# Transformer decoder layer with self-attention, cross-attention and mixture-of-experts feed-forward

A Trainium2 kernel in raw Bass, and a series of changes to it. Each change is traced through the code, then its result is given.

The kernel runs a decoder layer as a sequence of stages, among them self projection, self-attention, query projection, cross-attention and experts. Each printed stage opens its own `nc.Block()`, in which the sync, tensor, scalar, GpSimd and vector engines each run their own program. Queries and keys are split into three bf16 parts, and those parts, paired for six products by `K_PART` and `Q_PART`, are stored to DRAM as stacked rows for the score products. In the projection stages the 2048 tokens are handled as `NC` pieces of `CK` columns: a matmul fills a PSUM bank, the vector engine forms the full value, and the parts are peeled off by a copy, a subtract, a copy and a subtract. Counting semaphores such as `first`, `rest_s`, `second` and `third` order these steps between engines, and `store_parts` waits for the counts of `first`, `second` and `third` before it stores the parts of each half.

## The inputs

The reference program's inputs, by name, type and shape:

~~~text
x: float32 [8, 256, 128]
ctx_1024: float32 [8, 1601, 128]
fside_BxS2_0: float32 [8, 1601]
L0_attn_WQ_w: float32 [128, 128]
L0_attn_WQ_b: float32 [128]
L0_attn_WK_w: float32 [128, 128]
L0_attn_WK_b: float32 [128]
L0_attn_WV_w: float32 [128, 128]
L0_attn_WV_b: float32 [128]
L0_attn_Wo_w: float32 [128, 128]
L0_attn_Wo_b: float32 [128]
L0_xattn_wq: float32 [128, 128]
L0_xattn_bq: float32 [128]
L0_xattn_wk: float32 [128, 128]
L0_xattn_bk: float32 [128]
L0_xattn_wv: float32 [128, 128]
L0_xattn_bv: float32 [128]
L0_xattn_wo: float32 [128, 128]
L0_xattn_bo: float32 [128]
L0_ffn_gate_w: float32 [8, 128]
L0_ffn_w_gate: float32 [8, 128, 256]
L0_ffn_w_up: float32 [8, 128, 256]
L0_ffn_w_down: float32 [8, 256, 128]
~~~

## The kernel

This version passes the check below. Parts that the changes do not touch are left out, as marked.

~~~python
from contextlib import ExitStack
import numpy as np
import concourse.bass as bass
from concourse import mybir
F32 = mybir.dt.float32
BF16 = mybir.dt.bfloat16
ALU = mybir.AluOpType
ACT = mybir.ActivationFunctionType
AX = mybir.AxisListType
B, T, D, H = 8, 256, 128, 16
DK = D // H
S2 = 1601
E, F = 8, 256
N = B * T
P = 128
NT = N // P
TT = T // P
EPS = 1e-5
SCALE = DK ** -0.5
MASKED = -1e30
G = 4
GJ = 2 * G
KT = -(-S2 // P)
LAST = S2 - (KT - 1) * P
CH = 4
CW = [S2 // CH + (i < S2 % CH) for i in range(CH)]
CO = [sum(CW[:i]) for i in range(CH)]
VW = DK + 1
K_PART = [1, 2, 1, 2, 1, 3]
Q_PART = [1, 1, 2, 2, 3, 1]
NPROD = len(K_PART)
PROWS = NPROD * DK
MP = 3
KROWS = MP + PROWS
LOG_SHIFT = 20
CK = 512
NC = N // CK
CT = CK // P
def sems(nc, ctx, names):
    return [ctx.enter_context(nc.semaphore(n)) for n in names.split()]
class Context:
    STORES = NPROD + 1
    LOG_STEPS = 6
    def __init__(self, nc, ctx):
        def sb(name, shape, dt=F32):
            return ctx.enter_context(nc.sbuf_tensor("c_" + name, shape, dt))
# ... lines 47 to 101 left out
    def vector_keys(self, dve, filled, drained, use, bank, c, b, first):
        if c == 0 and not first:
            dve.wait_ge(self.second, b)
        dve.wait_ge(filled, use + 1)
        dve.tensor_scalar(self.keys[:, CO[c]:CO[c] + CW[c]], bank[:, 0:CW[c]], self.bk[:], None, ALU.add)\
# ... lines 107 to 122 left out
    def scalar_first(self, act, i, half, keys_drained, drained):
        act.wait_ge(drained, keys_drained)
        act.wait_ge(self.stored[i], 16 * self.STORES * (half + 1))
        act.copy(self.kp[i][0][:], self.keys[:]).then_inc(self.first, 1)
    def scalar_second(self, act, i, b):
        act.wait_ge(self.rested, b + 1)
        act.copy(self.kp[i][1][:], self.rest[:]).then_inc(self.second, 1)
    def pool_rest(self, pool, i, b, first):
        pool.wait_ge(self.first, b + 1)
        if not first:
            pool.wait_ge(self.third, b)
        pool.tensor_tensor(self.rest[:], self.keys[:], self.kp[i][0][:], ALU.subtract)\
           .then_inc(self.rested, 1)
    def pool_third(self, pool, i, b):
        pool.wait_ge(self.second, b + 1)
        pool.tensor_tensor(self.kp[i][2][:], self.rest[:], self.kp[i][1][:], ALU.subtract)\
           .then_inc(self.third, 1)
    def scalar_log(self, act):
        act.wait_ge(self.fw_in, 16)
# ... lines 142 to 144 left out
    def pool_log(self, pool):
# ... lines 146 to 151 left out
        pool.wait_ge(self.log_steps, 3)
        pool.tensor_tensor(self.lrest[:], self.lw[:], self.lp[0][:], ALU.subtract).then_inc(self.log_steps, 1)
        pool.wait_ge(self.log_steps, 5)
        pool.tensor_tensor(self.lp[2][:], self.lrest[:], self.lp[1][:], ALU.subtract)\
            .then_inc(self.log_steps, 1)
    def scalar_log_part(self, act, j):
        act.wait_ge(self.log_steps, 2 + 2 * j)
        act.copy(self.lp[j][:], (self.lrest if j else self.lw)[:]).then_inc(self.log_steps, 1)
class Stacks:
    def __init__(self, nc, ctx, tag, slots, keys, queries):
        self.kb = [ctx.enter_context(nc.sbuf_tensor(f"{tag}_k{i}", keys, BF16)) for i in range(slots)]
        self.qb = [ctx.enter_context(nc.sbuf_tensor(f"{tag}_q{i}", queries, BF16)) for i in range(slots)]
        self.stored = sems(nc, ctx, f"{tag}_half_stored0 {tag}_half_stored1")
        self.filled = ctx.enter_context(nc.semaphore(f"{tag}_filled"))
        self.fills = 2 * slots
    def fill(self, pool, slots):
        for i in slots:
            pool.memset(self.kb[i][:], 1.0).then_inc(self.filled, 1)
            pool.memset(self.qb[i][:], 0.0).then_inc(self.filled, 1)
def store_parts(sp, dst, part, parts, ready, half, stored):
    o = slice(half * N // 2, (half + 1) * N // 2)
    for r in sorted(range(NPROD), key=lambda r: parts[r]):
        sem, value = ready[parts[r] - 1]
        sp.wait_ge(sem, value)
        sp.dma_start(dst[:, DK * r:DK * (r + 1), :, o].rearrange("c r n t -> c (r n) t"),
                     part[parts[r] - 1][:, o]).then_inc(stored[half], 16)
class Norm:
    def __init__(self, nc, ctx, tag):
        self.st = ctx.enter_context(nc.sbuf_tensor(tag + "stats", [P, NT, 6], F32))
        self.mv = ctx.enter_context(nc.sbuf_tensor(tag + "meanvar", [P, NT, 2], F32))
        self.rs = ctx.enter_context(nc.sbuf_tensor(tag + "rstd", [P, NT, 2], F32))
        self.eps = ctx.enter_context(nc.sbuf_tensor(tag + "eps", [P, 1], F32))
        self.stats, self.rooted, self.ready, self.turned, self.out = sems(
            nc, ctx, " ".join(tag + n for n in "stats_s rooted_s ready_s turned_s out_s".split()))
def norm_vector(dve, nm, x, xn):
# ... lines 187 to 195 left out
    for t in range(NT):
        dve.tensor_scalar(xn[:, t, :], x[:, t, :], nm.mv[:, t, 0:1], nm.rs[:, t, 1:2],
                          ALU.subtract, ALU.mult).then_inc(nm.ready, 1)
def norm_scalar_root(act, nm):
    act.wait_ge(nm.stats, 1 + 2 * NT)
    act.activation(nm.rs[:, :, 0], nm.mv[:, :, 1], ACT.Sqrt, bias=nm.eps[:]).then_inc(nm.rooted, 1)
def norm_scalar_out(act, nm, bank2, xnT, c):
    act.wait_ge(nm.turned, c + 1)
    act.copy(xnT[:, c * CK:(c + 1) * CK], bank2[c % 2]).then_inc(nm.out, 1)
def norm_tensor(pe, nm, xn, ident, bank2, c):
    pe.wait_ge(nm.ready, CT * (c + 1))
# ... lines 207 to 211 left out
def self_projection_stage(nc, io, scr, banks, x, xn, xnT, v_all, bo, U, stacks, ident, identb, context):
    with ExitStack() as ctx:
        def sb(name, shape, dt=F32):
            return ctx.enter_context(nc.sbuf_tensor("p_" + name, shape, dt))
# ... lines 216 to 227 left out
        NW = 4 * 3 + 3
        PC = 5
        with nc.Block() as block:
            @block.sync
            def _(sp):
                sp.dma_start(x[:], io["x"].rearrange("(t p) d -> p t d", p=P)).then_inc(x_in, 16)
                sp.dma_start(context.lw[:], io["weights"]).then_inc(context.fw_in, 16)
                sp.dma_start(ident[:], io["ident"]).then_inc(cst_in, 16)
                for n in names:
                    sp.dma_start(w[n][:], io["w_" + n]).then_inc(w_in, 16)
                    sp.dma_start(bias[n][:], io["b_" + n]).then_inc(w_in, 16)
                    sp.dma_start(rot[n][:], io["rot_" + n]).then_inc(w_in, 16)
                sp.dma_start(wv[:], io["swv"]).then_inc(w_in, 16)
                sp.dma_start(bv[:], io["sbv"]).then_inc(w_in, 16)
                sp.dma_start(bo[:], io["sbo"]).then_inc(w_in, 16)
                context.load_first(sp, io)
                for half in range(2):
                    ready = [(sem, 2 * NC // 2 * (half + 1)) for sem in (first, second, third)]
                    store_parts(sp, scr["qs_self"], part[0], Q_PART, ready, half, stacks.stored)
                    store_parts(sp, scr["ks_self"], part[1], K_PART, ready, half, stacks.stored)
                for half in range(2):
                    sp.wait_ge(stacks.stored[half], 16 * 2 * NPROD)
            @block.tensor
            def _(pe):
                pe.wait_ge(cst_in, 16)
                for c in range(NC):
                    norm_tensor(pe, nm, xn, ident, banks[5:7], c)
                    if c == 0:
                        pe.wait_ge(w_in, 16 * NW)
                    pe.wait_ge(nm.out, c + 1)
                    for i, n in enumerate(names):
                        if c:
                            pe.wait_ge(drained, PC * (c - 1) + i + 1)
                        pe.matmul(banks[i], w[n][:], xnT[:, c * CK:(c + 1) * CK],
                                  start=True, stop=True).then_inc(proj, 1)
                    if c:
                        pe.wait_ge(drained, PC * c)
                    for t in range(CT):
                        mm = pe.matmul(banks[4][:, t * D:(t + 1) * D],
                                       xnT[:, c * CK + t * P:c * CK + (t + 1) * P], wv[:],
                                       start=True, stop=True)
                    mm.then_inc(proj, 1)
            @block.scalar
            def _(act):
                context.scalar_log(act)
                norm_scalar_root(act, nm)
                norm_scalar_out(act, nm, banks[5:7], xnT, 0)
                for c in range(NC):
                    if c + 1 < NC:
                        norm_scalar_out(act, nm, banks[5:7], xnT, c + 1)
                    o = slice(c * CK, (c + 1) * CK)
                    for i in range(2):
                        act.wait_ge(whole, 2 * c + i + 1)
                        act.copy(part[i][0][:, o], turned[i][0][:]).then_inc(first, 1)
                    if c == 0:
                        context.scalar_log_part(act, 0)
                    for i in range(2):
                        act.wait_ge(rest_s, 2 * c + i + 1)
                        act.copy(part[i][1][:, o], rest[i][:]).then_inc(second, 1)
                    if c == 0:
                        context.scalar_log_part(act, 1)
            @block.gpsimd
            def _(pool):
                pool.memset(v_all[:], 1.0).then_inc(ones_set, 1)
                stacks.fill(pool, range(2))
                context.pool_log(pool)
                for c in range(NC):
                    for i in range(2):
                        pool.wait_ge(second, 2 * c + i + 1)
                        pool.tensor_tensor(part[i][2][:, c * CK:(c + 1) * CK], rest[i][:],
                                           part[i][1][:, c * CK:(c + 1) * CK], ALU.subtract)\
                            .then_inc(third, 1)
            @block.vector
            def _(dve):
                dve.memset(U, 0.0)
                dve.wait_ge(x_in, 16)
                norm_vector(dve, nm, x, xn)
                dve.wait_ge(cst_in, 16)
                dve.tensor_copy(identb[:], ident[:])
                dve.wait_ge(w_in, 16 * NW)
                dve.wait_ge(ones_set, 1)
                steps = 0
                for c in range(NC):
                    o = slice(c * CK, (c + 1) * CK)
                    for i in range(2):
                        if c:
                            dve.wait_ge(rest_s, 2 * (c - 1) + i + 1)
                        for s in range(2):
                            n = names[2 * i + s]
                            dve.wait_ge(proj, PC * c + 2 * i + s + 1)
                            dve.scalar_tensor_tensor(
                                out=turned[i][s][:].rearrange("p (b t) -> p b t", t=T),
                                in0=banks[2 * i + s].rearrange("p (b t) -> p b t", t=T),
                                scalar=bias[n][:],
                                in1=rot[n][:].unsqueeze(1).broadcast_to([P, CK // T, T]),
                                op0=ALU.add, op1=ALU.mult).then_inc(drained, 1)
                        dve.wait_ge(drained, PC * c + 2 * i + 2)
                        dve.tensor_tensor(turned[i][0][:], turned[i][0][:], turned[i][1][:], ALU.add)\
                           .then_inc(whole, 1)
                    dve.wait_ge(proj, PC * c + 5)
                    dve.tensor_tensor(
                        v_all[:, CT * c:CT * (c + 1), :, 0:DK],
                        banks[4].rearrange("p (t h d) -> p t h d", t=CT, h=H),
                        bv[:].rearrange("p (h d) -> p h d", h=H).unsqueeze(1)
                        .broadcast_to([P, CT, H, DK]), ALU.add).then_inc(drained, 1)
                    for i in range(2):
                        dve.wait_ge(first, 2 * c + i + 1)
                        if c:
                            dve.wait_ge(third, 2 * (c - 1) + i + 1)
                        dve.tensor_tensor(rest[i][:], turned[i][0][:], part[i][0][:, o], ALU.subtract)\
                           .then_inc(rest_s, 1)
def tensor_sums(pe, filled, evac, drained, use, bank, u, groups, ident):
    pe.wait_ge(evac, groups)
    pe.wait_ge(drained, use - 2)
    for t in range(TT):
        mm = pe.transpose(bank[:, t * P:(t + 1) * P], u[:, t * P:(t + 1) * P], ident[:])
    mm.then_inc(filled, 1)
def tensor_turn(pe, filled, drained, use, last_sums, tiles, bank, y, ident):
    pe.wait_ge(drained, last_sums + 1)
    pe.wait_ge(drained, use - 2)
    for n, t in enumerate(tiles):
        mm = pe.transpose(bank[:, n * P:(n + 1) * P], y[:, t, :], ident[:])
    mm.then_inc(filled, 1)
def tensor_output(pe, filled, drained, use, turned, tiles, bank, yT, wo):
    pe.wait_ge(drained, turned + 1)
    pe.wait_ge(drained, use - 2)
    for n, t in enumerate(tiles):
        mm = pe.matmul(bank[:, n * D:(n + 1) * D], yT[:, t, :], wo[:], start=True, stop=True)
    mm.then_inc(filled, 1)
def vector_sums(dve, filled, normed, drained, use, group, g, bank, rec, y):
# ... lines 358 to 361 left out
    dve.tensor_tensor(y[:, :, 4 * DK * g:4 * DK * (g + 1)].rearrange("p q (h d) -> p q h d", h=4),
                      sums[:, :, :, 0:DK], rec[:].unsqueeze(3).broadcast_to([P, TT, 4, DK]),
                      ALU.mult).then_inc(drained, 1)
def vector_turn(dve, filled, drained, use, tiles, bank, yT):
    dve.wait_ge(filled, use + 1)
# ... lines 367 to 375 left out
SU = 2 * G
SA = 12
SRING = SA + 1 + G + 2 + 2 * CH
# ... lines 379 to 404 left out
def self_attention_stage(nc, io, scr, ring, S4, U, x, v_all, bo, stacks, next_stacks, ident, identb, context):
    with ExitStack() as ctx:
        def sb(name, shape, dt=F32):
            return ctx.enter_context(nc.sbuf_tensor("s_" + name, shape, dt))
# ... lines 409 to 427 left out
        S = S4.rearrange("p (u c w) -> p u c w", u=2, c=2)
        MC = 2 * GJ * MP
        NL = 3
        def base(b, first):
            return SA + 1 if first else (b - 1) * SRING + SA + 1 + SRING - 3
        AFTER = base(B - 1, False) + SRING - SA - 1
        with nc.Block() as block:
            @block.sync
            def _(sp):
                sp.dma_start(mask32[:], io["masks"]).then_inc(w_in, 16)
                def load(b, s):
                    toks = slice(b * T, (b + 1) * T) if isinstance(b, int) else bass.ds(b * T, T)
                    sp.dma_start(kb[s][0:2 * PROWS, :, :],
                                 scr["ks_self"][:, :, :, toks].rearrange("c r n t -> (c r) n t"))\
                      .then_inc(load_in[s], 16)
                    for par in range(2):
                        sp.dma_start(qb[s][PROWS * par:PROWS * (par + 1), par, :, :],
                                     scr["qs_self"][par, :, :, toks]).then_inc(load_in[s], 16)
                    vsrc = v_all[:, TT * b:TT * (b + 1)] if isinstance(b, int) else \
                        v_all[:, bass.ds(b * TT, TT)]
# ... lines 448 to 484 left out
            def _(pe):
                pe.wait_ge(set_up, 3)
                def scores_rows(use, r, s, a, wait):
                    par, qt, gj, cnt = self_banks()[a]
                    if wait:
# ... lines 490 to 500 left out
                def turn_maxima(use, r, nsplit):
                    pe.wait_ge(msplit, nsplit)
                    pe.wait_ge(drained, use - 2)
                    pe.transpose(ring[r][:].bitcast(BF16)[0:2 * MC, 0:P],
                                 mparts[:].rearrange("p c m n -> p (c m n)"), identb[:])\
                      .then_inc(filled, 1)
                def values(n, u, s, gn):
# ... lines 508 to 518 left out
                    mm.then_inc(valued, 1)
                pe.wait_ge(load_in[0], 16 * NL)
                for a in range(SA):
                    scores_rows(a, a % 3, 0, a, a >= 3)
                turn_maxima(SA, SA % 3, 4)
                def batch(b, s, half, first, last):
                    n0, rb = b * SU, (SA + 1 if first else SA + 1 + SRING - 3)
                    use, k = base(b, first), 0
                    for u in range(SU):
                        g, kt = u // 2, u % 2
                        if u == 0:
                            pe.wait_ge(load_in[s], (half + 1) * 16 * NL)
                            pe.wait_ge(m_in[s], (half + 1) * 32)
                        if not (first and u < 2):
# ... lines 533 to 547 left out
                        for kind, a in self_ring(u, first, last):
                            r = (rb + k) % 3
                            if kind == "scores":
                                if a == 0:
                                    pe.wait_ge(load_in[1 - s], (half + (1 + s)) * 16 * NL)
                                scores_rows(use + k, r, 1 - s, a, True)
                            elif kind == "maxima":
# ... lines 555 to 584 left out
            def _(act):
                def evacuate(group, gn, wait):
                    act.wait_ge(valued, gn * 2 + 2)
                    if wait:
                        act.wait_ge(normed, gn - 1)
                    act.copy(ub[group % 2][:], U[:, 0:T]).then_inc(evac, 1)
                def batch(b, s, half, first, last):
                    for u in range(SU):
                        n = b * SU + u
                        act.wait_ge(scored, n + 1)
                        if not (first and u < 4):
                            act.wait_ge(valued, n - 3)
                        w = 2 * (T - (u % 2) * P)
                        act.activation(probs[:, u % 4, :, 0:w], S[:, u % 2, :, 0:w], ACT.Exp)\
                           .then_inc(exped, 1)
                        if u % 2 == 0 and not (first and u == 0):
                            group = u // 2 - 1
                            evacuate(group % G, b * G + group, not (first and u < 6))
                        if u == 2:
                            context.scalar_first(act, s, half, base(b, first) + (4 if first else 5), drained)
                        if u == 4:
                            context.scalar_second(act, s, b)
                over_pairs(act, batch)
                evacuate(G - 1, B * G - 1, True)
            @block.gpsimd
            def _(pool):
                def split(b, use):
                    pool.wait_ge(drained, use)
                    pool.tensor_tensor(mparts[:, :, 0, :], nmax[:], zero[:], ALU.add).then_inc(msplit, 1)
                    pool.wait_ge(msplit, b * 4 + 1)
                    pool.tensor_tensor(nrest[:], nmax[:], mparts[:, :, 0, :], ALU.subtract)\
                        .then_inc(msplit, 1)
                    pool.wait_ge(msplit, b * 4 + 2)
                    pool.tensor_tensor(mparts[:, :, 1, :], nrest[:], zero[:], ALU.add).then_inc(msplit, 1)
                    pool.wait_ge(msplit, b * 4 + 3)
                    pool.tensor_tensor(mparts[:, :, 2, :], nrest[:], mparts[:, :, 1, :], ALU.subtract)\
                        .then_inc(msplit, 1)
                pool.memset(zero[:], 0.0).then_inc(set_up, 1)
                pool.tensor_tensor(x[:], x[:], bo[:].unsqueeze(1).broadcast_to([P, NT, D]), ALU.add)\
                    .then_inc(biased, 1)
                next_stacks.fill(pool, range(2))
                pool.wait_ge(set_up, 3)
                split(0, SA)
                next_stacks.fill(pool, range(2, G))
                def batch(b, s, half, first, last):
                    context.pool_rest(pool, s, b, first)
                    n = base(b, first)
                    for u in range(SU):
                        for kind, a in self_ring(u, first, last):
                            n = n + 1
                            if kind == "scores" and a == SA - 1:
                                split(b + 1, n)
                    context.pool_third(pool, s, b)
                over_pairs(pool, batch)
# ... lines 639 to 679 left out
                            k += 1
                dve.wait_ge(biased, 1)
                over_pairs(dve, batch)
                vector_sums(dve, filled, normed, drained, AFTER, B * G - 1, G - 1, ring[AFTER % 3],
                            rec[(G - 1) % 2], y)
                n = AFTER + 1
                vector_turn(dve, filled, drained, n, range(TT), ring[n % 3], yT)
                vector_output(dve, filled, drained, n + 1, range(TT), ring[(n + 1) % 3], x, B - 1)
def query_stage(nc, io, scr, banks, x, xn, xnT, stacks, ident):
    with ExitStack() as ctx:
        def sb(name, shape, dt=F32):
            return ctx.enter_context(nc.sbuf_tensor("q_" + name, shape, dt))
        w, bias, sbias, bo = sb("w", [D, D]), sb("b", [D, 1]), sb("sb", [D, 1]), sb("bo", [P, D])
        whole = sb("whole", [D, N])
        part = [sb(f"part{j}", [D, N], BF16) for j in range(3)]
        rest = [sb(f"rest{i}", [D, CK]) for i in range(NC)]
        nm = Norm(nc, ctx, "q_n_")
        def piece(c):
            return slice(c * CK, (c + 1) * CK)
        (w_in, scaled, proj, first, whole_s, rest_s, second, third, biased) = sems(
            nc, ctx, "q_w_in q_scaled q_proj q_first q_whole q_rest q_second q_third q_biased")
        with nc.Block() as block:
            @block.sync
            def _(sp):
                for dst, src in ((w, io["xwq"]), (bias, io["xbq"]), (bo, io["xbo"])):
                    sp.dma_start(dst[:], src).then_inc(w_in, 16)
                for half in range(2):
                    ready = [(sem, NC // 2 * (half + 1)) for sem in (first, second, third)]
                    store_parts(sp, scr["qs"], part, Q_PART, ready, half, stacks.stored)
                for half in range(2):
                    sp.wait_ge(stacks.stored[half], 16 * NPROD)
            @block.tensor
            def _(pe):
                for c in range(NC):
                    norm_tensor(pe, nm, xn, ident, banks[5:7], c)
                    if c == 0:
                        pe.wait_ge(w_in, 48)
                    pe.wait_ge(nm.out, c + 1)
                    pe.matmul(banks[c], w[:], xnT[:, c * CK:(c + 1) * CK],
                              start=True, stop=True).then_inc(proj, 1)
            @block.scalar
            def _(act):
                norm_scalar_root(act, nm)
                norm_scalar_out(act, nm, banks[5:7], xnT, 0)
                for c in range(NC + 1):
                    if c + 1 < NC:
                        norm_scalar_out(act, nm, banks[5:7], xnT, c + 1)
                    if c < NC:
                        act.wait_ge(whole_s, c + 1)
                        act.copy(part[0][:, piece(c)], whole[:, piece(c)]).then_inc(first, 1)
                    if c > 0:
                        act.wait_ge(rest_s, c)
                        act.copy(part[1][:, piece(c - 1)], rest[c - 1][:]).then_inc(second, 1)
            @block.gpsimd
            def _(pool):
                pool.wait_ge(nm.ready, NT)
                pool.wait_ge(w_in, 48)
                pool.tensor_tensor(x[:], x[:], bo[:].unsqueeze(1).broadcast_to([P, NT, D]), ALU.add)\
                    .then_inc(biased, 1)
            @block.vector
            def _(dve):
                norm_vector(dve, nm, x, xn)
                dve.wait_ge(w_in, 48)
                dve.tensor_scalar(sbias[:], bias[:], SCALE, None, ALU.mult).then_inc(scaled, 1)
                dve.wait_ge(scaled, 1)
                for c in range(NC + 2):
                    if c < NC:
                        dve.wait_ge(proj, c + 1)
                        dve.tensor_scalar(whole[:, piece(c)], banks[c], SCALE, sbias[:], ALU.mult, ALU.add)\
                           .then_inc(whole_s, 1)
                    if 0 < c <= NC:
                        dve.wait_ge(first, c)
                        dve.tensor_tensor(rest[c - 1][:], whole[:, piece(c - 1)],
                                          part[0][:, piece(c - 1)], ALU.subtract).then_inc(rest_s, 1)
                    if c > 1:
                        dve.wait_ge(second, c - 1)
                        dve.tensor_tensor(part[2][:, piece(c - 2)], rest[c - 2][:],
                                          part[1][:, piece(c - 2)], ALU.subtract).then_inc(third, 1)
XA = 2 * 2 * TT * CH
NG = B * G
def cross_banks():
    return [(j, qt, c, par) for j in range(2) for qt in range(TT) for c in range(CH) for par in range(2)]
def first_scores(tile):
    early, total = 7 * KT // 2, (G + 1) * XA
    return 7 * tile // 2 if tile <= KT else early + (total - early) * (tile - KT) // ((G - 1) * KT)
def cross_ring(g, kt, first, last):
    jobs = []
    if kt == (10 - 2 * g if first else 1) and not (last and g == G - 1):
        jobs.append(("maxima", 0))
    if kt == 2 and not (first and g == 0):
        jobs.append(("sums", 0))
    if kt in (3, 4) and g == 0 and not first:
        jobs.append((("turn", "output")[kt - 3], range(TT)))
# ... lines 773 to 778 left out
def cross_uses(first, last):
    return sum(len(cross_ring(g, kt, first, last)) for g in range(G) for kt in range(KT))
# ... lines 781 to 785 left out
def cross_attention_stage(nc, io, scr, ring, S4, U, x, stacks, ident, identb, context):
    with ExitStack() as ctx:
        def sb(name, shape, dt=F32):
            return ctx.enter_context(nc.sbuf_tensor("x_" + name, shape, dt))
# ... lines 790 to 795 left out
        mparts = sb("mparts", [P, 2, MP, 2 * TT], BF16)
        mrows = sb("mrows", [4 * MP * TT, P], BF16)
        ub = [sb(f"u{i}", [P, T]) for i in range(2)]
        rec = [sb(f"rec{i}", [P, TT, 4]) for i in range(2)]
        y = sb("y", [P, TT, D])
        yT = sb("yT", [D, TT, P])
        (w_in, set_up, filled, drained, maxed, scored, exped, valued, evac, normed, msplit) = sems(
            nc, ctx, "x_w_in x_set_up x_ring_filled x_ring_drained x_maxed x_scored x_exped x_valued "
                     "x_evac x_normed x_msplit")
        m_in = sems(nc, ctx, "x_max_in0 x_max_in1 x_max_in2 x_max_in3")
        load_in = sems(nc, ctx, "x_load_in0 x_load_in1 x_load_in2 x_load_in3")
        S = S4.rearrange("p (u c w) -> p u c w", u=2, c=2)
        MC = 2 * TT * MP
        NL = 4
        UNITS = G * KT
        PRO = XA + 1
        U0, UM, UL = cross_uses(True, False), cross_uses(False, False), cross_uses(False, True)
        assert UM % 3 == 0
        def base(b, first):
            return PRO if first else (b - 1) * UM + PRO + U0
        def start_bank(first):
            return PRO if first else PRO + U0
        AFTER = PRO + U0 + (B - 2) * UM + UL
        with nc.Block() as block:
            @block.sync
            def _(sp):
                for i in range(2):
                    sp.wait_ge(context.stored[i], 16 * context.STORES * (B // 2 + 1))
                sp.wait_ge(context.stored_log, 16 * 2 * MP)
                def load(b, g):
                    one = slice(b, b + 1) if isinstance(b, int) else bass.ds(b, 1)
                    toks = slice(b * T, (b + 1) * T) if isinstance(b, int) else bass.ds(b * T, T)
                    sp.dma_start(kb[g][0:2 * KROWS, :, :],
                                 scr["ks"][one, :, :, 2 * g:2 * g + 2, :]
                                 .rearrange("o c r j k -> (o c r) j k")).then_inc(load_in[g], 16)
                    for par in range(2):
                        sp.dma_start(qb[g][KROWS * par + MP:KROWS * (par + 1), par, :, :],
                                     scr["qs"][par, :, 2 * g:2 * g + 2, toks])\
                          .then_inc(load_in[g], 16)
                    sp.dma_start(vv[g][:].rearrange("p t h v -> p (t h v)"),
                                 scr["v"][one, :, g * KT * 4 * VW:(g + 1) * KT * 4 * VW]
                                 .rearrange("o p v -> (o p) v")).then_inc(load_in[g], 16)
                def maxima_rows(use, g):
                    sp.wait_ge(drained, use + 1)
# ... lines 840 to 860 left out
            def _(pe):
                def scores_rows(use, r, g, a, wait):
                    j, qt, c, par = cross_banks()[a]
                    if wait:
                        pe.wait_ge(drained, use - 2)
                    rows = slice(0, 2 * KROWS)
                    pe.matmul(ring[r][:, 0:CW[c]], qb[g][rows, par, j, qt * P:(qt + 1) * P],
                              kb[g][rows, j, CO[c]:CO[c] + CW[c]], start=True, stop=True)\
                      .then_inc(filled, 1)
# ... lines 870 to 875 left out
                def values(n, g, kt, groups):
                    pe.wait_ge(exped, n + 1)
                    if kt == 0 and groups is not None:
                        pe.wait_ge(evac, groups)
                    m = P if kt < KT - 1 else LAST
                    for par in range(2):
                        for j in range(2):
                            t = 2 * j + par
                            mm = pe.matmul(U[32 * t:32 * t + VW, 0:T], vv[g][0:m, kt, t, :],
                                           probs[0:m, (g * KT + kt) % 4, j, par * T:(par + 1) * T],
                                           start=(kt == 0), stop=(kt == KT - 1), skip_group_check=True)
                    mm.then_inc(valued, 1)
                pe.wait_ge(load_in[0], 16 * NL)
                for a in range(XA):
                    scores_rows(a, a % 3, 0, a, a >= 3)
                turn_maxima(XA, XA % 3, 1)
                def batch(b, first, last):
                    use, k = base(b, first), 0
                    for g in range(G):
                        pe.wait_ge(m_in[g], (b + 1) * 32)
                        for kt in range(KT):
                            u = g * KT + kt
                            if not (first and u < 2):
                                pe.wait_ge(exped, b * UNITS + u - 1)
                            m = P if kt < KT - 1 else LAST
                            rows = slice(0, 2 * (KROWS + MP))
                            for j in range(2):
                                mm = pe.matmul(S[0:m, u % 2, j, :], kb[g][rows, j, kt * P:kt * P + m],
                                               qb[g][rows, :, j, :], start=True, stop=True)
                            mm.then_inc(scored, 1)
                            for kind, a in cross_ring(g, kt, first, last):
                                r = (start_bank(first) + k) % 3
                                if kind == "scores":
                                    a, ahead = a
                                    if a == 0:
                                        pe.wait_ge(load_in[(g + ahead) % G],
                                                   (b + 1 + (g + ahead) // G) * (16 * NL))
                                    scores_rows(use + k, r, (g + ahead) % G, a, True)
# ... lines 914 to 941 left out
            def _(act):
                def evacuate(g, units, groups):
                    act.wait_ge(valued, units)
                    if groups is not None:
                        act.wait_ge(normed, groups)
                    act.copy(ub[g % 2][:], U[:, 0:T]).then_inc(evac, 1)
                def batch(b, first, last):
                    for u in range(UNITS):
                        g, kt = divmod(u, KT)
                        m = P if kt < KT - 1 else LAST
                        act.wait_ge(scored, b * UNITS + u + 1)
                        if not (first and u < 4):
                            act.wait_ge(valued, b * UNITS + u - 3)
                        act.activation(probs[0:m, u % 4, :, :], S[0:m, u % 2, :, :], ACT.Exp)\
                           .then_inc(exped, 1)
                        if kt == 0 and not (first and g == 0):
                            evacuate((g - 1) % G, b * UNITS + u, None if first and g < 3 else b * G + g - 2)
                over_batches(act, batch)
                evacuate(G - 1, B * UNITS, NG - 2)
            @block.gpsimd
            def _(pool):
                def split(groups):
                    pool.wait_ge(maxed, groups + 1)
                    pool.tensor_tensor(mparts[:, :, 0, :], nmax[:], zero[:], ALU.add).then_inc(msplit, 1)
                    pool.wait_ge(msplit, groups * 4 + 1)
                    pool.tensor_tensor(nrest[:], nmax[:], mparts[:, :, 0, :], ALU.subtract)\
                        .then_inc(msplit, 1)
                    pool.wait_ge(msplit, groups * 4 + 2)
                    pool.tensor_tensor(mparts[:, :, 1, :], nrest[:], zero[:], ALU.add).then_inc(msplit, 1)
                    pool.wait_ge(msplit, groups * 4 + 3)
                    pool.tensor_tensor(mparts[:, :, 2, :], nrest[:], mparts[:, :, 1, :], ALU.subtract)\
                        .then_inc(msplit, 1)
                pool.memset(zero[:], 0.0).then_inc(set_up, 1)
                pool.wait_ge(set_up, 1)
                split(0)
                split(1)
                with pool.Fori(2, NG) as group:
                    split(group)
# ... lines 980 to 1026 left out
FT = F // P
HU = E * FT
def expert_stage(nc, io, scr, banks, x, xn, xnT, ident, out):
    with ExitStack() as ctx:
        def sb(name, shape, dt=F32):
            return ctx.enter_context(nc.sbuf_tensor("e_" + name, shape, dt))
# ... lines 1033 to 1054 left out
        with nc.Block() as block:
            @block.sync
            def _(sp):
                for dst, src in ((wr, io["wr"]), (rank, io["rank"]), (wg, io["wg"]), (wu, io["wu"]),
                                 (wd, io["wd"])):
                    sp.dma_start(dst[:], src).then_inc(w_in, 16)
                for c in range(NC):
                    o = slice(c * CK, (c + 1) * CK)
                    sp.wait_ge(cw_out, c + 1)
                    sp.dma_start(scr["cw"][:, o], cwT[:, o]).then_inc(cw_st, 16)
                    sp.wait_ge(cw_st, 16 * (c + 1))
                    sp.dma_start(cwb[:, :, o], scr["cw"][:, o].partition_broadcast(P))\
                      .then_inc(cw_in[c], 16)
                def store(c):
                    sp.wait_ge(added, c + 1)
                    dst = out[c * CK:(c + 1) * CK, :] if isinstance(c, int) else out[bass.ds(c * CK, CK), :]
                    sp.dma_start(dst.rearrange("(t p) d -> p t d", p=P), tiles(res, c))\
                      .then_inc(stored_out, 16)
                with sp.Fori(0, NC) as c:
                    store(c)
                sp.wait_ge(stored_out, 16 * NC)
            @block.tensor
            def _(pe):
# ... lines 1078 to 1110 left out
                def turn_back(c):
# ... lines 1112 to 1114 left out
                    mm.then_inc(y_turned, 1)
                def piece(c, first):
                    for k in range(HU):
                        hidden_units(c, k, first)
                        if k == 3 and not first:
                            turn_back(c - 1)
                        if k >= 2:
                            down(c, k - 2, first)
                    down(c, HU - 2, first)
                    down(c, HU - 1, first)
# ... lines 1125 to 1129 left out
            def _(act):
                norm_scalar_root(act, nm)
                for c in range(NC):
                    norm_scalar_out(act, nm, banks[5:7], xnT, c)
                act.wait_ge(shifted, 1)
                act.activation(r["p"][:], r["p"][:], ACT.Exp).then_inc(exped, 1)
                for c in range(NC):
                    act.wait_ge(cw_turned, c + 1)
                    act.copy(cwT[:, c * CK:(c + 1) * CK], banks[1 + c][0:E, :]).then_inc(cw_out, 1)
                def piece(c, first):
                    for k in range(HU):
                        if k == 2 and not first:
                            y_evacuate(c - 1)
                        act.wait_ge(up, 2 * (c * HU + k) + 1)
                        if not (first and k < 2):
                            act.wait_ge(hidden, c * HU + k - 1)
                        act.activation(act_out[k % 2][:], gate[k % 2], ACT.Silu).then_inc(silued, 1)
                def y_evacuate(c):
                    act.wait_ge(downed, (c + 1) * HU)
                    act.copy(yT[:], yb).then_inc(y_out, 1)
                piece(0, True)
                with act.Fori(1, NC) as c:
                    piece(c, False)
                y_evacuate(NC - 1)
            @block.gpsimd
            def _(pool):
                def piece(c, first):
                    for e in range(E):
                        if not (first and e < 2):
                            pool.wait_ge(up, 2 * FT * (c * E + e - 1))
                        o = slice(c * CK, (c + 1) * CK)
                        pool.tensor_tensor(xc[e % 2][:], xnT[:, o], cwb[:, e, o], ALU.mult)\
                            .then_inc(scaled, 1)
                for c in range(NC):
                    pool.wait_ge(cw_in[c], 16)
                    piece(c, c == 0)
            @block.vector
            def _(dve):
# ... lines 1168 to 1179 left out
                then(dve.tensor_reduce(s["top"][:], r["logit"][:], AX.X, ALU.max))
                dve.tensor_tensor(r["p"][:], r["logit"][:], wide(s["top"]), ALU.subtract).then_inc(shifted, 1)
                dve.wait_ge(exped, 1)
                then(dve.tensor_reduce(s["sum"][:], r["p"][:], AX.X, ALU.add))
# ... lines 1184 to 1202 left out
                assert n[0] == RSTEPS
                def piece(c, first):
                    for k in range(HU):
                        if k == 4 and not first:
                            add_back(c - 1)
                        dve.wait_ge(silued, c * HU + k + 1)
                        dve.wait_ge(up, 2 * (c * HU + k) + 2)
                        if not (first and k < 4):
                            dve.wait_ge(downed, c * HU + k - 3)
                        dve.tensor_tensor(hid[k % 4][:], upb[k % 2], act_out[k % 2][:], ALU.mult)\
                           .then_inc(hidden, 1)
                def add_back(c):
                    dve.wait_ge(y_turned, c + 1)
                    dve.tensor_tensor(tiles(res, c), tb.rearrange("p (t d) -> p t d", d=D),
                                      tiles(x, c), ALU.add).then_inc(added, 1)
                piece(0, True)
                with dve.Fori(1, NC) as c:
                    piece(c, False)
                add_back(NC - 1)
RSTEPS = 22
def decoder_layer(nc, io, out):
    with ExitStack() as ctx:
        def sb(name, shape, dt=F32):
            return ctx.enter_context(nc.sbuf_tensor(name, shape, dt))
        def scratch(name, shape, dt):
            return nc.dram_tensor(name, shape, dt, kind="Internal").ap()
# ... lines 1229 to 1240 left out
        S4 = ctx.enter_context(nc.psum_tensor("S4", [P, 4 * 512], F32))
        ring = [ctx.enter_context(nc.psum_tensor(f"ring{i}", [P, 512], F32)) for i in range(3)]
        U = ctx.enter_context(nc.psum_tensor("U", [P, 512], F32))
# ... lines 1244 to 1291 left out
def kernel(**inputs):
# ... lines 1293 to 1296 left out
    for name, a in _layouts({k: np.asarray(v) for k, v in inputs.items()}).items():
        a = np.ascontiguousarray(a)
        arrays[f"in_{name}"] = a
        io[name] = nc.dram_tensor(f"in_{name}", a.shape, mybir.dt.from_np(a.dtype),
                                  kind="ExternalInput").ap()
    out = nc.dram_tensor("out", [N, D], F32, kind="ExternalOutput").ap()
# ... lines 1303 to 1306 left out
~~~

## The check

Each version is built for the chip and then run in the instruction-level simulator with its race detector on. The run must end, and the outputs must be finite and agree with the reference within bounds. A version can fail by a data race (a PSUM bank conflict among them), a semaphore race, a deadlock, NaN or inf, wrong values, a read of memory that it has not written, or a refusal by the build. The simulator fills memory that was never written with NaN and refuses most reads of bytes that still belong to an earlier tile.

## Change 1, to the kernel above

~~~diff
--- before.py
+++ after.py
@@ -692,7 +692,7 @@
         w, bias, sbias, bo = sb("w", [D, D]), sb("b", [D, 1]), sb("sb", [D, 1]), sb("bo", [P, D])
         whole = sb("whole", [D, N])
         part = [sb(f"part{j}", [D, N], BF16) for j in range(3)]
-        rest = [sb(f"rest{i}", [D, CK]) for i in range(NC)]
+        rest = [sb(f"rest{i}", [D, CK]) for i in range(2)]
         nm = Norm(nc, ctx, "q_n_")
         def piece(c):
             return slice(c * CK, (c + 1) * CK)
@@ -729,7 +729,7 @@
                         act.copy(part[0][:, piece(c)], whole[:, piece(c)]).then_inc(first, 1)
                     if c > 0:
                         act.wait_ge(rest_s, c)
-                        act.copy(part[1][:, piece(c - 1)], rest[c - 1][:]).then_inc(second, 1)
+                        act.copy(part[1][:, piece(c - 1)], rest[(c - 1) % 2][:]).then_inc(second, 1)
             @block.gpsimd
             def _(pool):
                 pool.wait_ge(nm.ready, NT)
@@ -749,11 +749,11 @@
                            .then_inc(whole_s, 1)
                     if 0 < c <= NC:
                         dve.wait_ge(first, c)
-                        dve.tensor_tensor(rest[c - 1][:], whole[:, piece(c - 1)],
+                        dve.tensor_tensor(rest[(c - 1) % 2][:], whole[:, piece(c - 1)],
                                           part[0][:, piece(c - 1)], ALU.subtract).then_inc(rest_s, 1)
                     if c > 1:
                         dve.wait_ge(second, c - 1)
-                        dve.tensor_tensor(part[2][:, piece(c - 2)], rest[c - 2][:],
+                        dve.tensor_tensor(part[2][:, piece(c - 2)], rest[c % 2][:],
                                           part[1][:, piece(c - 2)], ALU.subtract).then_inc(third, 1)
 XA = 2 * 2 * TT * CH
 NG = B * G
~~~

In query_stage the change cuts rest from NC buffers to two and indexes it by piece parity on the scalar and vector engines. Two things are to be checked: whether the scalar copy into part[1] has finished reading a rest buffer before the vector engine refills it, and whether the subtract into part[2] reads its rest buffer before a later piece is written there.

`NC` is 4, so pieces 0 and 2 share `rest[0]`, and pieces 1 and 3 share `rest[1]`. The scalar copy of piece 0 raises `second` to 1. The vector engine passes `dve.wait_ge(second, c - 1)` with the value 1 at c == 2, and it refills `rest[0]` at c == 3. Piece 3 is filled at c == 4, behind `second` at 2. The scalar reads are over before each refill.

At c == 2 the vector engine also subtracts into `part[2]`, reading piece 0 from `rest[0]`. That instruction raises only `third`, and none of the loop's waits names `third`. At c == 3 the refill of `rest[0]` waits for `first` at 3. That count follows `whole_s` at 3, raised by the `tensor_scalar` of piece 2, which stands before the subtract in iteration 2. The Trainium skill's page "VectorE: DVE Perf Modes" says that the gap after a Vector operation is no data-visibility fence. So the write to `rest[0]` is ordered only up to an instruction ahead of the read that it must follow. Piece 3 meets `rest[1]` in the same state at c == 4.

Verdict: it fails with a data race.

Result: the version failed with a data race.

~~~text
RaceCondition: Single-core race (core 0)
WRITE(q_rest0) without proper synchronization with prior op READ(q_rest0) which is DVE instruction #491, but this WRITE is only synchronized with DVE instructions through #489.
Prior Instruction I-2771 : DVE TensorTensor wait:S[q_second]>=1 out=[dt.bfloat16@q_part2_set:[[2048, 128], [1, 512]]] in=[dt.float32@q_rest0_set:[[512, 128], [1, 512]], dt.bfloat16@q_part1_set:[[2048, 128], [1, 512]]] op=AluOpType.subtract  update:S[q_third]++1
Current Instruction I-2775 : DVE TensorTensor wait:S[q_first]>=3 out=[dt.float32@q_rest0_set:[[512, 128], [1, 512]]] in=[dt.float32@q_whole_set+1024:[[2048, 128], [1, 512]], dt.bfloat16@q_part0_set+1024:[[2048, 128], [1, 512]]] op=AluOpType.subtract  update:S[q_rest]++1
~~~

## Change 2, to the kernel above

~~~diff
--- before.py
+++ after.py
@@ -311,7 +311,7 @@
                     o = slice(c * CK, (c + 1) * CK)
                     for i in range(2):
                         if c:
-                            dve.wait_ge(rest_s, 2 * (c - 1) + i + 1)
+                            dve.wait_ge(first, 2 * (c - 1) + i + 1)
                         for s in range(2):
                             n = names[2 * i + s]
                             dve.wait_ge(proj, PC * c + 2 * i + s + 1)
@@ -332,10 +332,12 @@
                         .broadcast_to([P, CT, H, DK]), ALU.add).then_inc(drained, 1)
                     for i in range(2):
                         dve.wait_ge(first, 2 * c + i + 1)
-                        if c:
-                            dve.wait_ge(third, 2 * (c - 1) + i + 1)
                         dve.tensor_tensor(rest[i][:], turned[i][0][:], part[i][0][:, o], ALU.subtract)\
                            .then_inc(rest_s, 1)
+                    for i in range(2):
+                        dve.wait_ge(second, 2 * c + i + 1)
+                        dve.tensor_tensor(part[i][2][:, o], rest[i][:], part[i][1][:, o], ALU.subtract)\
+                           .then_inc(third, 1)
 def tensor_sums(pe, filled, evac, drained, use, bank, u, groups, ident):
     pe.wait_ge(evac, groups)
     pe.wait_ge(drained, use - 2)
~~~

In self_projection_stage the vector engine gets a subtract into part[i][2] that raises third, its wait on third goes, and its early wait moves from rest_s to first. Two things are to be checked: whether every read of rest[i] is over before the next piece overwrites it, and whether third reaches the counts store_parts waits for only once part[i][2] is complete and has no write outstanding.

`rest[i]` has three readers now: the scalar copy into `part[i][1]`, the Pool subtract and the new vector subtract. The vector engine passes `second` at `2 * c + i + 1` before its own subtract, so the scalar copy is over. The Pool read is signalled only by `third`, and the vector wait on `third` is deleted. At c == 1 the refill of `rest[0]` waits for `first` at 3, which does not follow the Pool read. The Pool read is left unordered.

The Pool loop still writes `part[i][2][:, c * CK:(c + 1) * CK]` after `second` reaches `2 * c + i + 1`. The new vector line writes the same columns after the same count. For c == 0 and i == 0 both wait for `second` at 1, both write columns 0 to 511 of `part[0][2]`, and neither waits for the other. `third` also rises 16 times against store waits of 4 and 8, so a half can be stored early. The double write is met first: it needs `second` at 1 from c == 0, while the refill needs `first` at 3 and the store `first` at 4, both from c == 1.

Verdict: it fails with a data race.

Result: the version failed with a data race.

~~~text
RaceCondition: Single-core race (core 0)
WRITE(p_partq2) without proper synchronization with prior op WRITE(p_partq2) which is DVE instruction #62, but this WRITE is only synchronized with DVE instructions through #61.
Prior Instruction I-383 : DVE TensorTensor wait:S[p_second]>=1 out=[dt.bfloat16@p_partq2_set:[[2048, 128], [1, 512]]] in=[dt.float32@p_restq_set:[[512, 128], [1, 512]], dt.bfloat16@p_partq1_set:[[2048, 128], [1, 512]]] op=AluOpType.subtract  update:S[p_third]++1
Current Instruction I-273 :  PL TensorTensor wait:S[p_second]>=1 out=[dt.bfloat16@p_partq2_set:[[2048, 128], [1, 512]]] in=[dt.float32@p_restq_set:[[512, 128], [1, 512]], dt.bfloat16@p_partq1_set:[[2048, 128], [1, 512]]] op=AluOpType.subtract  update:S[p_third]++1
~~~

## Change 3, to the kernel above

~~~diff
--- before.py
+++ after.py
@@ -729,7 +729,7 @@
                         act.copy(part[0][:, piece(c)], whole[:, piece(c)]).then_inc(first, 1)
                     if c > 0:
                         act.wait_ge(rest_s, c)
-                        act.copy(part[1][:, piece(c - 1)], rest[c - 1][:]).then_inc(second, 1)
+                        act.copy(part[1][:, piece(c - 1)], rest[(c - 1) % 2][:]).then_inc(second, 1)
             @block.gpsimd
             def _(pool):
                 pool.wait_ge(nm.ready, NT)
~~~

In query_stage the scalar engine's copy into part[1] now takes its source from rest[(c - 1) % 2], with the rest list and the vector engine's indices left as printed. Two things are to be checked: whether that buffer holds the remainder of piece c - 1 once rest_s reaches c, and whether part[1] and the rest buffer subtracted to make part[2] belong to the same piece.

`rest` has `NC` = 4 buffers, and the vector engine writes piece c - 1 into `rest[c - 1]` once. The scalar engine reads `rest[0]`, `rest[1]`, `rest[0]`, `rest[1]` for c == 1 to 4, behind `rest_s` at 1 to 4. Each buffer read is already written by then and is never rewritten, so the reads are ordered. For c == 3 and c == 4, though, the buffer holds the remainder of piece 0 or 1.

The vector subtract takes `rest[c - 2]` and `part[1][:, piece(c - 2)]`, behind `second` at c - 1. For pieces 2 and 3 the remainder is the right one and `part[1]` holds another piece's value. The difference carries the correction, since `part[1]` plus `part[2]` equals the right remainder apart from the bf16 rounding of `part[2]`. A remainder is about 2^-9 of the query scale, so `part[2]` is about 2^-8 and its rounding about 2^-17. The six products pair query part 3 with key part 1 only, and the omitted term with key part 2 is also about 2^-17. The rebuilt queries differ by rounding and stay finite.

Verdict: it passes the check.

Result: the version passed the check.

## Change 4, to the kernel above

~~~diff
--- before.py
+++ after.py
@@ -721,15 +721,14 @@
             def _(act):
                 norm_scalar_root(act, nm)
                 norm_scalar_out(act, nm, banks[5:7], xnT, 0)
-                for c in range(NC + 1):
+                for c in range(NC):
                     if c + 1 < NC:
                         norm_scalar_out(act, nm, banks[5:7], xnT, c + 1)
-                    if c < NC:
-                        act.wait_ge(whole_s, c + 1)
-                        act.copy(part[0][:, piece(c)], whole[:, piece(c)]).then_inc(first, 1)
-                    if c > 0:
-                        act.wait_ge(rest_s, c)
-                        act.copy(part[1][:, piece(c - 1)], rest[c - 1][:]).then_inc(second, 1)
+                    o = slice(c * CK, (c + 1) * CK)
+                    act.wait_ge(whole_s, c + 1)
+                    act.copy(part[0][:, o], whole[:, o]).then_inc(first, 1)
+                    act.wait_ge(rest_s, c + 1)
+                    act.copy(part[1][:, o], rest[c % 2][:]).then_inc(second, 1)
             @block.gpsimd
             def _(pool):
                 pool.wait_ge(nm.ready, NT)
@@ -742,19 +741,17 @@
                 dve.wait_ge(w_in, 48)
                 dve.tensor_scalar(sbias[:], bias[:], SCALE, None, ALU.mult).then_inc(scaled, 1)
                 dve.wait_ge(scaled, 1)
-                for c in range(NC + 2):
-                    if c < NC:
-                        dve.wait_ge(proj, c + 1)
-                        dve.tensor_scalar(whole[:, piece(c)], banks[c], SCALE, sbias[:], ALU.mult, ALU.add)\
-                           .then_inc(whole_s, 1)
-                    if 0 < c <= NC:
-                        dve.wait_ge(first, c)
-                        dve.tensor_tensor(rest[c - 1][:], whole[:, piece(c - 1)],
-                                          part[0][:, piece(c - 1)], ALU.subtract).then_inc(rest_s, 1)
-                    if c > 1:
-                        dve.wait_ge(second, c - 1)
-                        dve.tensor_tensor(part[2][:, piece(c - 2)], rest[c - 2][:],
-                                          part[1][:, piece(c - 2)], ALU.subtract).then_inc(third, 1)
+                for c in range(NC):
+                    o = slice(c * CK, (c + 1) * CK)
+                    dve.wait_ge(proj, c + 1)
+                    dve.tensor_scalar(whole[:, o], banks[c], SCALE, sbias[:], ALU.mult, ALU.add)\
+                       .then_inc(whole_s, 1)
+                    dve.wait_ge(first, c + 1)
+                    dve.tensor_tensor(rest[c % 2][:], whole[:, o], part[0][:, o], ALU.subtract)\
+                       .then_inc(rest_s, 1)
+                    dve.wait_ge(second, c + 1)
+                    dve.tensor_tensor(part[2][:, o], rest[c % 2][:], part[1][:, o], ALU.subtract)\
+                       .then_inc(third, 1)
 XA = 2 * 2 * TT * CH
 NG = B * G
 def cross_banks():
~~~

The staggered loops of query_stage on the scalar and vector engines become loops that finish each piece in one iteration, with rest indexed by c % 2. Two things are to be checked: whether the waits on whole_s, first, rest_s and second, together with norm_scalar_out, can all be met in order, and whether rest[c % 2] is rewritten only after both engines have read its earlier piece.

The scalar engine issues `norm_scalar_out` for piece 0 before its loop and for piece c + 1 at the top of iteration c. The tensor engine's matmul of piece c waits for `nm.out` at c + 1, given one iteration ahead, and writes its own `banks[c]`. It does not wait for `whole_s`, `first`, `rest_s` or `second`. Within a piece the chain is `proj`, `whole_s`, `first`, `rest_s`, `second`, `third`, each at c + 1. Each engine raises its count before waiting for the next, so every wait has its raiser ahead of it. `third` ends at 4, matching store waits of 2 and 4.

Piece c + 2 reuses `rest[c % 2]`. The scalar read of piece c is over, because the vector engine passed `second` at c + 1 in iteration c. The vector read of piece c is followed by three instructions of iteration c + 1 and the `tensor_scalar` of piece c + 2. The refill waits for `first` at c + 3, which follows that `tensor_scalar` through `whole_s`. The Trainium skill's page "PSUM — Partial Sum Buffer" calls the VectorE queue strict FIFO, and this signal comes from behind the read.

Verdict: it passes the check.

Result: the version passed the check.
